# A change to a kernel

A Trainium2 kernel in raw Bass. Each change is traced through the code before it is run; then its result is given, and at the end why.

## The inputs

The reference program's inputs, by name, type and shape:

~~~text
L0_attn_x: float32 [16, 256, 128]
L0_attn_Wq: float32 [128, 128]
L0_attn_Wk: float32 [128, 128]
L0_attn_Wv: float32 [128, 128]
L0_ffn_ln1_w: float32 [128]
L0_ffn_ln1_b: float32 [128]
L0_ffn_ln2_w: float32 [128]
L0_ffn_ln2_b: float32 [128]
L0_ffn_w_qkv: float32 [128, 384]
L0_ffn_b_qkv: float32 [384]
L0_ffn_w_o: float32 [128, 128]
L0_ffn_b_o: float32 [128]
L0_ffn_w_gate: float32 [128, 8]
L0_ffn_w1: float32 [8, 128, 512]
L0_ffn_b1: float32 [8, 512]
L0_ffn_w2: float32 [8, 512, 128]
L0_ffn_b2: float32 [8, 128]
L1_attn_P_q: float32 [16, 128, 64]
L1_attn_P_k: float32 [16, 128, 64]
L1_attn_P_v: float32 [16, 128, 64]
L1_attn_P_o: float32 [16, 128, 64]
L1_ffn_gate_w: float32 [16, 128]
L1_ffn_w1: float32 [16, 128, 256]
L1_ffn_w2: float32 [16, 256, 128]
~~~

## The kernel

This version passes the check below. Parts that the changes do not touch are left out, as marked.

~~~python
from contextlib import ExitStack
import concourse.bass as bass
from concourse import mybir
F32 = mybir.dt.float32
F32R = mybir.dt.float32r
BF16 = mybir.dt.bfloat16
I32 = mybir.dt.int32
U32 = mybir.dt.uint32
ALU = mybir.AluOpType
ACT = mybir.ActivationFunctionType
AX = mybir.AxisListType
ds = bass.ds
# ... lines 13 to 19 stand in the diff
w_turned w_turned_copied pq_turned pq_copied pk_turned pk_copied a_made a_copied po_turned po_copied b1_turned b1_copied
# ... lines 21 to 27 stand in the diff
share_ready v1_ready o1_ready o1_turned o1_copied y_ready y_added out_sent
""".split()
def build(nc, A, out):
    B, S, D = A["L0_attn_x"].shape
    NT = B * S // P
    QT = S // P
# ... lines 34 to 37 left out
    SCALE = 1.0 / float(HD) ** 0.5
# ... lines 39 to 41 left out
    E0, _, F0 = A["L0_ffn_w1"].shape
    E1, _, F1 = A["L1_ffn_w1"].shape
    TOP = 2
    SLOTS = 256
    STEPS0 = NT * P * TOP // SLOTS + E0
    CAP = int(1.25 * NT * P * TOP / E1)
    CT = CAP // P
    ROWS0 = STEPS0 * SLOTS
    ROWS1 = E1 * CAP
    HALF = CAP // 2
    assert S == 256 and D == P and CAP % P == 0 and F0 == 512 and F1 == 256 and ROWS0 % P == 0
    with ExitStack() as ctx:
        def sb(name, shape, dt=F32, into=ctx):
            return into.enter_context(nc.sbuf_tensor(name, shape, dt))
        s = {n: ctx.enter_context(nc.semaphore(n)) for n in SEMAPHORES}
        rows_sent = [ctx.enter_context(nc.semaphore(f"rows_sent{j}")) for j in range(4)]
        m_sent = [ctx.enter_context(nc.semaphore(f"m_sent{j}")) for j in range(4)]
# ... lines 59 to 65 stand in the diff
        X = sb("X", [P, NT, D])
        XN = sb("XN", [P, NT, D])
        YN = sb("YN", [P, NT, D])
        HB = sb("HB", [P, NT, D])
        stats = sb("stats", [P, NT, 6])
        st = sb("st", [P, 6, NT])
        ident = sb("ident", [P, P])
        identb = sb("identb", [P, P], BF16)
        ones = sb("ones", [P, P])
        before = sb("before", [P, P])
# ... lines 76 to 78 left out
        lnw = sb("lnw", [P, 4])
        bqk = sb("bqk", [P, 2])
        bv = sb("bv", [P, D])
# ... lines 82 to 87 stand in the diff
        Pv = sb("Pv", [P, HEADS * DV])
        xs = [sb(f"xs{a}", [P, QT, D]) for a in range(2)]
        xT = [sb(f"xT{a}", [P, S]) for a in range(2)]
        revi = sb("revi", [P, E1], I32)
        rev = sb("rev", [P, E1])
        stepi = sb("stepi", [P, STEPS0], I32)
        stepf = sb("stepf", [P, STEPS0])
        dumpi = sb("dumpi", [P, NT, TOP], I32)
        dump = sb("dump", [P, NT, TOP])
        capi = sb("capi", [P, E1], I32)
        capb = sb("capb", [P, E1])
        top = sb("top", [P, TOP, NT])
        tj = sb("tj", [P, TOP, NT])
        tw = sb("tw", [P, TOP, NT])
        tmp = sb("tmp", [P, 4, NT])
        slot = sb("slot", [P, TOP, NT])
        slot_to = sb("slot_to", [P, TOP, NT], I32)
        slot_from = sb("slot_from", [P, TOP, NT], I32)
        cnt = sb("cnt", [P, 4, E0])
        cnti = sb("cnti", [P, E0], I32)
        emapf = sb("emapf", [P, STEPS0])
# ... lines 109 to 116 stand in the diff
            wraw = sb("wraw", [P, 3, D], F32, early)
            b1raw = sb("b1raw", [E0 * F0 // P, P], F32, early)
            wg1raw = sb("wg1raw", [E1, D], F32, early)
# ... lines 120 to 124 left out
        with ExitStack() as routing:
            LG = sb("LG", [P, NT, E1], F32, routing)
            OH = sb("OH", [P, TOP, NT, E1], F32, routing)
# ... lines 128 to 134 stand in the diff
        with ExitStack() as first:
            nat = [sb(f"nat{a}", [P, 4, S], F32R, first) for a in range(2)]
            rows = [sb(f"rows{j}", [P, GROUPS, 2, S], F32R, first) for j in range(4)]
            va = [sb(f"va{j}", [P, QT, HEADS, 32], F32, first) for j in range(4)]
            negm = [sb(f"negm{a}", [P, QT, HEADS], F32, first) for a in range(2)]
# ... lines 140 to 152 left out
        den = [sb(f"den{p}", [P, QT, HEADS]) for p in range(2)]
        num = [sb(f"num{p}", [P, QT, HEADS]) for p in range(2)]
        share = [sb(f"share{p}", [P, QT, HEADS]) for p in range(2)]
        O1 = sb("O1", [P, HEADS * DV])
# ... lines 157 to 163 stand in the diff
        @block.sync
        def _(sp):
            xv = A["L0_attn_x"].rearrange("b (q p) d -> p (b q) d", p=P)
            step = NT // 4
            for i in range(4):
                sp.dma_start(X[:, i * step:(i + 1) * step, :], xv[:, i * step:(i + 1) * step, :]).then_inc(s["x_loaded"], 16)
            loads = [(wraw[:, i, :], A[n]) for i, n in enumerate(("L0_attn_Wq", "L0_attn_Wk", "L0_attn_Wv"))]
            loads += [(wqkv[1][:, :, :], A["L0_ffn_w_qkv"].rearrange("d (t e) -> d t e", t=3)), (wo[:, :], A["L0_ffn_w_o"])]
            loads += [(lnw[:, i:i + 1], A[n].rearrange("(d a) -> d a", a=1))
                      for i, n in enumerate(("L0_ffn_ln1_w", "L0_ffn_ln1_b", "L0_ffn_ln2_w", "L0_ffn_ln2_b"))]
# ... lines 174 to 179 stand in the diff
                sp.dma_start(dst, src).then_inc(s["w_loaded"], 16)
            assert len(loads) == W_LOADS
            for dst, n in ((praw, "L1_attn_P_q"), (kraw, "L1_attn_P_k"), (oraw, "L1_attn_P_o")):
                sp.dma_start(dst[:, :, :], A[n].rearrange("h d k -> d h k")).then_inc(s["p_loaded"], 16)
            sp.dma_start(Pv[:, :].rearrange("d (h v) -> d h v", h=HEADS), A["L1_attn_P_v"].rearrange("h d v -> d h v")).then_inc(s["p_loaded"], 16)
            sp.wait_ge(s["zero_ready"], 1)
            for table, n in ((xg[0], ROWS0), (xg[1], ROWS1)):
# ... lines 187 to 189 left out
            def stage(pas, q, j):
                q, j = q + j // 4, j % 4
                src = (YN, XN)[pas]
                if not isinstance(q, int) or 4 * q + j >= 2:
                    sp.wait_ge(s["xt_turned"], 4 * q + j - 1)
                sp.dma_start(xs[j % 2][:, :, :], src[:, ds(8 * q + 2 * j - 2 * B * pas, 2), :]).then_inc(xs_staged[j], 16)
# ... lines 196 to 207 left out
            def attention(pas):
# ... lines 209 to 226 left out
                job(q0, 0, 4)
                with sp.Fori(q0, last - 1) as q:
                    for j in range(1, 5):
# ... lines 230 to 248 stand in the diff
            def load_x(i, p):
# ... lines 250 to 259 stand in the diff
                sp.wait_ge(s["e_added"], i + 1)
                sp.dma_start(yg[0][ds(i * SLOTS, SLOTS), :].rearrange("(k p) d -> p k d", p=P), ex[p]["y"][:, 0:2, :]).then_inc(e_stored[p], 16)
            for i in range(2):
                e = expert_of(i)
# ... lines 264 to 283 stand in the diff
                sp.dma_start(xs[p][:, :, :], XN[:, ds(2 * b, 2), :]).then_inc(xs_staged[p], 16)
            stage1(0, 0)
            stage1(1, 1)
            with sp.Fori(0, B // 2 - 1) as h:
                for p in range(2):
                    stage1(2 * h + p + 2, p)
            sp.wait_ge(s["scattered"], 32 * NT * TOP)
            def load_tokens(e, p):
                sp.dma_start(ex[p]["x"][:, :, :], xg[1][ds(e * CAP, CAP), :].rearrange("(k p) d -> p k d", p=P)).then_inc(x_in[p], 16)
            def load_w1(e, p):
                sp.dma_start(ex[p]["w1"][:, 0:F1], A["L1_ffn_w1"][ds(e, 1), :, :].rearrange("a d f -> d (a f)")).then_inc(up_in[p], 16)
            def load_w2(e, p):
                sp.dma_start(ex[p]["w2"][:, 0:F1 // P, :], A["L1_ffn_w2"][ds(e, 1), :, :].rearrange("a (f p) d -> p (a f) d", p=P)).then_inc(down_in[p], 16)
            def store_expert(e, p):
                sp.wait_ge(s["e_added"], STEPS0 + e + 1)
                sp.dma_start(yg[1][ds(e * CAP, CAP), :].rearrange("(k p) d -> p k d", p=P), ex[p]["y"][:, :, :]).then_inc(e_stored[p], 16)
# ... lines 300 to 303 left out
            with sp.Fori(0, E1 // 2 - 1) as h:
                for p in range(2):
                    e = 2 * h + p
                    sp.wait_ge(s["e_turned"], STEPS0 + e + 1)
                    load_tokens(e + 2, p)
                    sp.wait_ge(s["e_hidden"], STEPS0 + e + 1)
# ... lines 310 to 315 left out
            for i in range(4):
                sp.wait_ge(s["combined"], TOP * NT + TOP * step * (i + 1))
                sp.dma_start(ov[:, i * step:(i + 1) * step, :], X[:, i * step:(i + 1) * step, :]).then_inc(s["out_sent"], 16)
            sp.wait_ge(s["out_sent"], 64)
        @block.gpsimd
        def _(pool):
            pool.memset(ident[:, :], 0.0).then_inc(s["ident_zero"], 1)
# ... lines 323 to 336 left out
            pool.iota(revi[:, :], pattern=[[-1, E1]], base=E1, channel_multiplier=0).then_inc(s["consts_made"], 1)
            pool.iota(stepi[:, :], pattern=[[1, STEPS0]], base=0, channel_multiplier=0).then_inc(s["consts_made"], 1)
            pool.iota(dumpi[:, :, :], pattern=[[P * TOP, NT], [1, TOP]], base=ROWS1, channel_multiplier=TOP).then_inc(s["consts_made"], 1)
            pool.iota(capi[:, :], pattern=[[CAP, E1]], base=0, channel_multiplier=0).then_inc(s["consts_made"], 1)
            for j in range(4):
                pool.memset(rows[j][:, :, 0, :].bitcast(F32), 0.0).then_inc(s["rows_init"], 1)
                pool.memset(rows[j][:, :, 1, :].bitcast(F32), 1.0).then_inc(s["rows_init"], 1)
# ... lines 344 to 355 stand in the diff
                        n = TOP * t + k
                        if n >= 4:
                            pool.wait_ge(s["combined"], TOP * NT * l + n - 3)
                        pool.indirect_dma_start(
                            out=got[n % 4][:, :], out_offset=None, in_=yg[l],
# ... lines 361 to 372 stand in the diff
                    pool.wait_ge(s["diag_summed"], n - 1)
                eye = ident[:, :].unsqueeze(1).broadcast_to([P, 4, P])
# ... lines 375 to 385 stand in the diff
        @block.scalar
        def _(act):
            def root(r):
# ... lines 389 to 391 left out
            act.activation(identb[:, :], ident[:, :], ACT.Copy).then_inc(s["consts_made"], 1)
# ... lines 393 to 395 left out
            act.activation(PqT[:, :, :], ps_s.rearrange("p b (c d) -> p (b c) d", d=D), ACT.Copy).then_inc(s["pq_copied"], 1)
            act.wait_ge(s["pk_turned"], 1)
            act.activation(PkT[:, :, :], ps_t.rearrange("p b (c d) -> p (b c) d", d=D), ACT.Copy).then_inc(s["pk_copied"], 1)
            act.wait_ge(s["po_turned"], 1)
            act.activation(PoT[:, :, :], ps_m.rearrange("p b (c d) -> p (b c) d", d=D), ACT.Copy).then_inc(s["po_copied"], 1)
            act.wait_ge(s["a_made"], 1)
            act.activation(AH[:, :, :].rearrange("p (c a) d -> p a c d", a=2), ps[:, 0:4, :].rearrange("p (a b) (c d) -> p a (b c) d", a=2, d=D), ACT.Copy, scale=float(DK) ** 0.5).then_inc(s["a_copied"], 1)
            def exps(n, u, skip=False):
# ... lines 404 to 406 left out
                act.activation(probs[:, u % 2, :, :], ps_t.rearrange("p b (g q) -> p (b g) q", g=2), ACT.Exp,
                               scale=SCALE).then_inc(s["exp_done"], 1)
            def attention(pas):
                q0 = JOBS // 8 * pas
                def copy_o(n):
                    act.wait_ge(s["ot_turned"], n + 1)
                    act.activation(oT[:, :], ps_m[:, 0, 0:S], ACT.Copy).then_inc(s["ot_copied"], 1)
                def job(n, first=False, new=False):
# ... lines 415 to 421 left out
                    act.activation(ctxT[:, :, :], ps_pv.rearrange("p b (c q) -> p (b c) q", c=2), ACT.Copy).then_inc(s["ct_copied"], 1)
                n0 = 4 * q0
                job(n0, True, pas == 0)
                with act.Fori(q0, q0 + JOBS // 8 - 1) as q:
                    for j in range(1, 5):
                        job(4 * q + j)
                for n in range(n0 + JOBS // 2 - 3, n0 + JOBS // 2):
# ... lines 429 to 453 stand in the diff
                if not (isinstance(b, int) and b == 0 and g < 2):
                    act.wait_ge(s["s1_ready"], 4 * b + g - 1)
                act.wait_ge(s["u_ready"], 5 * b + g + 2)
                act.activation(U[g % 2][:, :, :], ps_s.rearrange("p b (c q) -> p (b c) q", c=2), ACT.Copy).then_inc(s["u_copied"], 1)
            def exps1(b, g, p):
                n, gp = 4 * b + g, g % 2
                if not (isinstance(b, int) and b == 0 and g < 2):
# ... lines 461 to 486 left out
            def gelu1(e, p):
                act.wait_ge(s["e_hidden"], STEPS0 + e + 1)
                act.wait_ge(s["e_out"], STEPS0 + e - 1)
                act.activation(ex[p]["g"][:, :, :], ps[:, 2:6, 0:HALF], ACT.Gelu).then_inc(s["e_gelu"], 1)
            with act.Fori(0, E1 // 2) as h:
# ... lines 492 to 494 left out
        def _(dve):
            steps = [0]
            def then(ins):
# ... lines 498 to 507 stand in the diff
                dve.tensor_tensor(st[:, 1, :], me, mo, ALU.subtract).then_inc(s["dve_step"], 1)
                steps[0] += 2
                then(dve.tensor_tensor(st[:, 2, :], ve, vo, ALU.add))
                then(dve.tensor_scalar(st[:, 0, :], st[:, 0, :], 0.5, None, ALU.mult))
                then(dve.scalar_tensor_tensor(out=st[:, 1, :], in0=st[:, 1, :], scalar=0.25, in1=st[:, 1, :], op0=ALU.mult, op1=ALU.mult))
                then(dve.scalar_tensor_tensor(out=st[:, 2, :], in0=st[:, 2, :], scalar=1.0 / D, in1=st[:, 1, :], op0=ALU.mult, op1=ALU.add))
                dve.tensor_scalar(st[:, 3, :], st[:, 2, :], EPS, None, ALU.add).then_inc(s["spread_ready"], 1)
                dve.wait_ge(s["root_ready"], r + 1)
                then(dve.reciprocal(st[:, 5, :], st[:, 4, :]))
                with dve.Fori(0, NT // 8) as h:
                    for k in range(8):
                        t = 8 * h + k
                        dve.tensor_scalar(flat(dst[:, ds(t, 1), :]), flat(src[:, ds(t, 1), :]), st[:, 0, ds(t, 1)], st[:, 5, ds(t, 1)],
                                          ALU.subtract, ALU.mult).then_inc(s[ready], 1)
                dve.wait_ge(s[ready], done)
# ... lines 523 to 525 left out
            dve.wait_ge(s["w_loaded"], 16 * W_LOADS)
# ... lines 527 to 529 left out
            dve.tensor_copy(wg[1][:, :], ps_pv[:, 1, 0:E1]).then_inc(s["w_turned_copied"], 1)
            dve.tensor_copy(b1T[:, :], ps_pv[:, 1, E1:E1 + E0 * F0 // P]).then_inc(s["w_turned_copied"], 1)
# ... lines 532 to 535 left out
            def attention(pas):
                q0 = JOBS // 8 * pas
                def turn(n, p):
                    dve.wait_ge(s["xt_turned"], n + 1)
                    if pas == 1:
                        dve.tensor_copy(xT[p][:, :], ps_m[:, 1, 0:S]).then_inc(s["xt_copied"], 1)
                    else:
                        dve.tensor_scalar(xT[p][:, :], ps_m[:, 1, 0:S], lnw[:, 0:1], lnw[:, 1:2], ALU.mult, ALU.add).then_inc(s["xt_copied"], 1)
                def split(n, j, t):
# ... lines 545 to 547 left out
                    src = ps_m[:, 1, t * S:(t + 1) * S]
                    if pas == 1:
                        dve.tensor_copy(nat[p][:, hi, :], src).then_inc(s["qk_split"], 1)
                        dve.wait_ge(s["qk_split"], 4 * n + 2 * t + 1)
                        dve.tensor_tensor(nat[p][:, lo, :], src, nat[p][:, hi, :].bitcast(F32), ALU.subtract).then_inc(s["qk_split"], 1)
                    else:
                        dve.tensor_scalar(nat[p][:, hi, :], src, bqk[:, t:t + 1], None, ALU.add).then_inc(s["qk_split"], 1)
                        dve.wait_ge(s["qk_split"], 4 * n + 2 * t + 1)
                        dve.scalar_tensor_tensor(out=nat[p][:, lo, :], in0=src, scalar=bqk[:, t:t + 1], in1=nat[p][:, hi, :].bitcast(F32),
                                                 op0=ALU.add, op1=ALU.subtract).then_inc(s["qk_split"], 1)
                def keep_v(n, j):
                    vsrc = ps_m[:, 0, S:2 * S].rearrange("p (k h e) -> p k h e", k=QT, h=HEADS)
                    for k in range(QT):
                        if pas == 1:
                            dve.tensor_copy(va[j % 4][:, k, :, 0:HD], vsrc[:, k]).then_inc(s["v_copied"], 1)
                        else:
                            dve.tensor_tensor(va[j % 4][:, k, :, 0:HD], vsrc[:, k], bv[:, :].rearrange("p (h e) -> p h e", h=HEADS), ALU.add).then_inc(s["v_copied"], 1)
                def reduce(n, p, u):
                    c, ip, sq = u // 4, u // 2 % 2, u % 2
                    dve.wait_ge(s["s_ready"], 8 * n + u + 1)
                    dve.tensor_reduce(negm[p][:, sq, :].rearrange("p (g i) -> p i g", i=4)[:, 2 * ip:2 * ip + 2, 2 * c:2 * c + 2],
                                      ps_s.rearrange("p b (g k) -> p b g k", g=2), AX.X, ALU.max, negate=True).then_inc(s["s_reduced"], 1)
# ... lines 570 to 572 left out
                def normalise(n):
# ... lines 574 to 576 left out
                    for k in range(QT):
# ... lines 578 to 580 left out
                        for c in range(2):
                            dve.tensor_tensor(ok[:, c], wk[:, c, :, :, 0:HD], rk[:, c].unsqueeze(3).broadcast_to([P, 4, 2, HD]),
                                              ALU.mult).then_inc(s["o_ready"], 1)
                def add(n):
                    if pas == 0:
# ... lines 586 to 591 stand in the diff
                        dve.tensor_tensor(x, x, o[:, :, :], ALU.add).then_inc(s["x_added"], 1)
                        dve.wait_ge(s["x_added"], n - B + 1)
                n0 = 4 * q0
                for j in range(3):
# ... lines 596 to 604 left out
                def job(q, j, more, first=False):
# ... lines 606 to 622 left out
                    if pas == 0 and not first:
                        add(n - 1)
                last = q0 + JOBS // 8 - 1
                job(q0, 0, 3, True)
                with dve.Fori(q0, last) as q:
                    for j in range(1, 5):
                        job(q, j, 3)
                for j in range(1, 4):
                    job(last, j, 3 - j)
                normalise(4 * last + 3)
# ... lines 633 to 656 stand in the diff
                if l == 1:
                    dve.tensor_copy(tmp[:, 0, :], LG[:, :, 0]).then_inc(s["odds_ready"], 1)
                    dve.wait_ge(s["odds_ready"], 4)
                    then(dve.tensor_scalar(tb, ta, 1.0, None, ALU.add))
                    then(dve.reciprocal(lg, tb))
                for k in range(TOP):
                    then(dve.tensor_reduce(top[:, k, :], lg, AX.X, ALU.max))
                    then(dve.tensor_tensor(ta, lg, all_experts(top[:, k, :], E), ALU.is_equal))
                    then(dve.tensor_tensor(ta, ta, revb, ALU.mult))
# ... lines 666 to 671 left out
                if l == 0:
                    dve.tensor_tensor(tmp[:, 0, :], top[:, 1, :], top[:, 0, :], ALU.subtract).then_inc(s["odds_ready"], 1)
                dve.tensor_tensor(rk, OH[:, 0, :, 0:E], OH[:, 1, :, 0:E], ALU.add).then_inc(s["sums_ready"], 1)
                dve.wait_ge(s["sums_ready"], 2 * l + 2)
# ... lines 676 to 728 left out
                dve.tensor_copy(tmp[:, 3, :], top[:, 0, :]).then_inc(s["slots_ready"], 1)
                if l == 0:
                    dve.wait_ge(s["odds_ready"], 2)
# ... lines 732 to 742 left out
                dve.tensor_copy(tmp[:, 1, :], tw[:, 1, :]).then_inc(s["weights_ready"], 1)
                dve.wait_ge(s["weights_ready"], l + 1)
            def combine(l):
                with dve.Fori(0, NT // 2) as h:
                    for n in range(4):
                        t, k = n // 2, n % 2
                        x = flat(X[:, ds(2 * h + t, 1), :])
                        dve.wait_ge(gathered[n], 16 * (NT // 2 * l + h + 1))
                        if k:
# ... lines 752 to 757 stand in the diff
            dve.wait_ge(s["x_added"], B)
            then(dve.tensor_tensor(X[:, :, :], X[:, :, :], HB[:, :, :], ALU.add))
            def turn0(i, p):
                dve.wait_ge(s["e_turned"], i + 1)
                if not isinstance(i, int) or i >= 2:
# ... lines 763 to 773 stand in the diff
                turn0(2 + p, p)
                add0(p, p, 0)
            with dve.Fori(1, STEPS0 // 2 - 1) as h:
                for p in range(2):
                    turn0(2 * h + 2 + p, p)
                    add0(2 * h + p, p, h)
# ... lines 780 to 786 stand in the diff
                dve.tensor_copy(xT[p][:, :], ps_s[:, 0, 0:S]).then_inc(s["u_copied"], 1)
            def maxima(b, g):
                n, gp = 4 * b + g, g % 2
                if not (isinstance(n, int) and n < 2):
                    dve.wait_ge(s["exp1_done"], n - 1)
                dve.wait_ge(s["s0_ready"], n + 1)
                dve.tensor_reduce(nm[gp][:, 0, :], ps[:, 2, :].rearrange("p (i k) -> p i k", i=4), AX.X, ALU.max, negate=True).then_inc(s["max0_ready"], 1)
                dve.wait_ge(s["s1_ready"], n + 1)
                dve.tensor_reduce(nm[gp][:, 1, :], ps[:, 3:5, :].rearrange("p b (i k) -> p (b i) k", i=2), AX.X, ALU.max, negate=True).then_inc(s["max1_ready"], 1)
            def diagonal(b, g, p):
                n, gp = 4 * b + g, g % 2
                dve.wait_ge(s["diag_masked"], 2 * n + 2)
                dve.tensor_reduce(num[p][:, :, 4 * g:4 * g + 4], DG[gp][:, :, :, :], AX.X, ALU.add).then_inc(s["diag_summed"], 1)
            def shares(b, p):
# ... lines 801 to 804 left out
                dve.tensor_tensor(share[p][:, :, :], share[p][:, :, :], num[p][:, :, :], ALU.mult).then_inc(s["share_ready"], 1)
                dve.wait_ge(s["share_ready"], b + 1)
            def weigh(b, k, p):
                dve.wait_ge(s["v1_ready"], 2 * b + k + 1)
                dve.tensor_tensor(O1[:, :].rearrange("p (h v) -> p h v", h=HEADS), ps[:, 5:7, :].rearrange("p b (h v) -> p (b h) v", v=DV),
                                  share[p][:, k, :].unsqueeze(2).broadcast_to([P, HEADS, DV]), ALU.mult).then_inc(s["o1_ready"], 1)
            def copy_o(b, k):
                dve.wait_ge(s["o1_turned"], 2 * b + k + 1)
                dve.tensor_copy(O1T[:, :, :], ps[:, 5:7, :].rearrange("p b (c t) -> p (b c) t", t=P)).then_inc(s["o1_copied"], 1)
            def add_y(b, k):
                dve.wait_ge(s["y_ready"], 2 * b + k + 1)
                x = flat(X[:, ds(2 * b + k, 1), :])
                dve.tensor_tensor(x, ps[:, 7, 0:D], x, ALU.add).then_inc(s["y_added"], 1)
# ... lines 818 to 852 left out
            dve.wait_ge(s["y_added"], QT * B)
            def turn1(e, p):
                dve.wait_ge(s["e_turned"], STEPS0 + e + 1)
                dve.tensor_copy(ex[p]["xT"][:, :], ps[:, 0:2, :].rearrange("p b n -> p (b n)")[:, 0:CAP]).then_inc(s["e_copied"], 1)
            def add1(e, p, h):
                dve.wait_ge(s["e_out"], STEPS0 + e + 1)
                dve.wait_ge(e_stored[p], 16 * (STEPS0 // 2) + 16 * h)
                dve.tensor_copy(ex[p]["y"][:, :, :], ps[:, 6:8, :].rearrange("p b (k d) -> p (b k) d", d=D)[:, 0:CT, :]).then_inc(s["e_added"], 1)
# ... lines 861 to 870 left out
        def _(pe):
            pe.wait_ge(s["ident_ready"], 1)
            pe.wait_ge(s["w_loaded"], 16 * W_LOADS)
# ... lines 874 to 877 left out
            pe.transpose(ps_pv[:, 1, E1:E1 + nb], b1raw[:, :], ident[0:nb, 0:nb]).then_inc(s["w_turned"], 1)
            pe.wait_ge(s["p_loaded"], 64)
            for raw, bank, ready in ((praw, 0, "pq_turned"), (kraw, 2, "pk_turned"), (oraw, 6, "po_turned")):
                for c in range(HEADS // 2):
                    last = pe.transpose(ps[:, bank + c // 4, (c % 4) * D:(c % 4 + 1) * D], raw[:, 2 * c:2 * c + 2, :].rearrange("p a k -> p (a k)"), ident[:, :])
                last.then_inc(s[ready], 1)
# ... lines 884 to 893 left out
            def attention(pas):
# ... lines 895 to 962 left out
                def job(q, j, more, first=False):
# ... lines 964 to 967 left out
                    for u in range(UNITS):
# ... lines 969 to 975 left out
                        if u == 0:
                            if first:
                                projected(n0 + 3)
                            elif pas == 0 and not (isinstance(n, int) and n == 1):
                                pe.wait_ge(s["h_added"], n - 1)
# ... lines 981 to 1020 left out
                if pas == 0:
                    pe.wait_ge(s["h_added"], n)
                else:
                    pe.wait_ge(s["o_ready"], 4 * n)
                turn_c(n)
                if pas == 0:
# ... lines 1027 to 1050 stand in the diff
                pe.matmul(ps[:, 5, 0:NT * E], ones[:, :], chosen, start=True, stop=True).then_inc(s["sums_ready"], 1)
            pe.wait_ge(s["rows_init"], 12)
            attention(0)
            pe.wait_ge(s["h_added"], B)
            pe.wait_ge(s["consts_made"], 9)
            route(0)
            pe.wait_ge(s["slots_ready"], 1)
            attention(1)
            pe.wait_ge(s["x_added"], B)
            def turn(i, p, h):
                pe.wait_ge(x_in[p], 16 * h + 16)
                if not isinstance(i, int) or i >= 2:
                    pe.wait_ge(s["e_copied"], i - 1)
                for k in range(2):
# ... lines 1065 to 1071 stand in the diff
                for f in range(F0 // P):
                    last = pe.matmul(ps[:, 2 * p + f // 2, (f % 2) * SLOTS:(f % 2 + 1) * SLOTS], ex[p]["w1"][:, f * P:(f + 1) * P],
# ... lines 1074 to 1080 stand in the diff
                for k in range(2):
                    for f in range(F0 // P):
                        last = pe.matmul(ps[:, 6 + p, k * D:(k + 1) * D], ex[p]["g"][:, f, k * P:(k + 1) * P], ex[p]["w2"][:, f, :],
                                         start=(f == 0), stop=(f == F0 // P - 1))
# ... lines 1085 to 1098 left out
            half = STEPS0 // 2 - 1
# ... lines 1100 to 1103 left out
            pe.wait_ge(s["slots_ready"], 2)
# ... lines 1105 to 1116 left out
            def scores1(b, g, p):
# ... lines 1118 to 1122 left out
                pe.matmul(ps[:, 2, :], identb[:, :], tri0[:, :, :], start=False, stop=True).then_inc(s["s0_ready"], 1)
# ... lines 1124 to 1176 left out
            for k in range(QT):
                values1(B - 1, k, 1)
                turn_o(B - 1, k)
                output1(B - 1, k)
            pe.wait_ge(s["exp1_done"], 4 * B)
            half = STEPS0 // 2
            def turn_e(e, p, h):
                pe.wait_ge(x_in[p], 16 * half + 16 * h + 16)
                for k in range(CT):
# ... lines 1186 to 1192 stand in the diff
                    for c in range(2):
                        last = pe.matmul(ps[:, 2 + 2 * f + c, 0:HALF], ex[p]["w1"][:, f * P:(f + 1) * P], ex[p]["xT"][:, c * HALF:(c + 1) * HALF],
# ... lines 1195 to 1201 stand in the diff
                for k in range(CT):
                    for f in range(F1 // P):
                        last = pe.matmul(ps[:, 6 + k // 4, (k % 4) * D:(k % 4 + 1) * D], act_of[:, f, k * P:(k + 1) * P], ex[p]["w2"][:, f, :],
# ... lines 1205 to 1207 left out
            with pe.Fori(0, E1 // 2 - 1) as h:
# ... lines 1209 to 1236 left out
~~~

## The check

Each version is built for the chip and then run in the instruction-level simulator with its race detector on. The run must end, and the outputs must be finite and agree with the reference within bounds. A version can fail by a data race, a semaphore race, a deadlock, NaN or inf, wrong values, a read of memory that it has not written, or a refusal by the build. The simulator fills memory that was never written with NaN and refuses most reads of bytes that still belong to an earlier tile. The race detector takes semaphore waits and drains, with what follows from them, as order. Queue order serves between TensorE's matmuls and transposes, except in the row-tile case below; on another engine it does not order a compute instruction's write after an earlier compute instruction's read, whatever the distance. It also counts as data races, when nothing orders them, two engines on one PSUM bank and 32-partition quadrant, reads included; two matmuls from different row tiles of one tiling mode into one bank and quadrant; and two Pool instructions in which different Q7 cores both read or both write the same 16 partitions, the cores being counted from each operand's start partition. A wait on an engine's compute instruction covers its earlier compute instructions. Most reads of SBUF or PSUM bytes last written under another tensor's name are refused, padding included.

## Change 1, to the kernel above

~~~diff
--- before.py
+++ after.py
@@ -13,7 +13,7 @@
 P = 128
 EPS = 1e-5
 NEVER = -1e38
-W_LOADS = 16
+W_LOADS = 17
 SEMAPHORES = """
 x_loaded w_loaded p_loaded moe_w_loaded ident_zero ident_ready consts_made zero_ready tables_zeroed dve_step
 stats_taken spread_ready root_ready xn_ready yn_ready hb_ready
@@ -21,7 +21,7 @@
 xt_turned xt_copied qkv_done qk_split v_copied
 s_ready s_reduced m_turned m_copied st_ready exp_done pv_done ct_copied ct_turned rec_done o_ready
 ot_turned ot_copied wo_done h_added x_added rows_init
-rt_staged0 rt_staged1 rt_turned rt_copied rt_logits rt_kept odds_ready sums_ready slots_ready weights_ready
+rt_turned rt_copied rt_logits rt_kept odds_ready sums_ready slots_ready weights_ready
 scattered x_in0 x_in1 up_in0 up_in1 down_in0 down_in1 e_turned e_copied e_hidden e_gelu e_out e_added e_stored0 e_stored1
 gathered0 gathered1 gathered2 gathered3 combined base_added
 u_ready u_copied s0_ready s1_ready max0_ready max1_ready exp0_done exp1_done diag_masked diag_summed
@@ -59,7 +59,6 @@
         xs_staged = [ctx.enter_context(nc.semaphore(f"xs_staged{j}")) for j in range(4)]
         x_in, up_in, down_in = ([s[f"{n}{p}"] for p in range(2)] for n in ("x_in", "up_in", "down_in"))
         e_stored = [s["e_stored0"], s["e_stored1"]]
-        rt_staged = [s["rt_staged0"], s["rt_staged1"]]
         gathered = [s[f"gathered{k}"] for k in range(4)]
         xg = [nc.dram_tensor("xg0", (ROWS0, D), F32).ap(), nc.dram_tensor("xg1", (ROWS1 + NT * P * TOP, D), F32).ap()]
         yg = [nc.dram_tensor("yg0", (ROWS0, D), F32).ap(), nc.dram_tensor("yg1", (ROWS1, D), F32).ap()]
@@ -82,6 +81,7 @@
         bo = sb("bo", [P, D])
         wqkv = [sb(f"wqkv{a}", [P, 3, D]) for a in range(2)]
         b1T = sb("b1T", [P, E0 * F0 // P])
+        b2all = sb("b2all", [P, E0, D])
         wg = [sb("wg0", [P, E0]), sb("wg1", [P, E1])]
         AH = sb("AH", [P, HEADS, D])
         PoT = sb("PoT", [P, HEADS // 2, D])
@@ -109,8 +109,7 @@
         emap = sb("emap", [P, STEPS0], I32)
         def expert_buffers(into):
             return [dict(x=sb(f"ex{p}", [P, CT, D], F32, into), w1=sb(f"ew1{p}", [P, F0], F32, into),
-                         w2=sb(f"ew2{p}", [P, F0 // P, D], F32, into), b1=sb(f"eb1{p}", [P, F0 // P], F32, into),
-                         b2=sb(f"eb2{p}", [P, D], F32, into), xT=sb(f"exT{p}", [P, CAP], F32, into),
+                         w2=sb(f"ew2{p}", [P, F0 // P, D], F32, into), xT=sb(f"exT{p}", [P, CAP], F32, into),
                          y=sb(f"ey{p}", [P, CT, D], F32, into)) for p in range(2)]
         with ExitStack() as early:
             zeros = sb("zeros", [P, 2048], F32, early)
@@ -128,7 +127,6 @@
             RK = sb("RK", [P, NT, E1], F32, routing)
             TA = sb("TA", [P, NT, E1], F32, routing)
             TB = sb("TB", [P, NT, E1], F32, routing)
-            xr = [sb(f"xr{p}", [P, 4, D], F32, routing) for p in range(2)]
             rT = [sb(f"rT{p}", [P, 4 * P], F32, routing) for p in range(2)]
         ex = expert_buffers(ctx)
         got = [sb(f"got{k}", [P, D]) for k in range(4)]
@@ -157,7 +155,6 @@
         O1T = sb("O1T", [P, HEADS // 2, P])
         ps = ctx.enter_context(nc.psum_tensor("ps", [P, 8, 512], F32))
         ps_s, ps_t, ps_pv, ps_m = ps[:, 0:2, :], ps[:, 2:4, :], ps[:, 4:6, :], ps[:, 6:8, :]
-        LAYER = [dict(E=E0, src=YN), dict(E=E1, src=XN)]
         def flat(ap):
             return ap.rearrange("p a d -> p (a d)")
         block = ctx.enter_context(nc.Block())
@@ -174,6 +171,7 @@
             loads += [(bqk[:, t:t + 1], A["L0_ffn_b_qkv"][t * D:(t + 1) * D].rearrange("(e a) -> e a", a=1)) for t in range(2)]
             loads += [(bv[:, :], A["L0_ffn_b_qkv"][2 * D:3 * D].rearrange("(a e) -> a e", a=1).broadcast_to([P, D])),
                       (bo[:, :], A["L0_ffn_b_o"].rearrange("(a e) -> a e", a=1).broadcast_to([P, D])),
+                      (b2all[:, :, :], A["L0_ffn_b2"].rearrange("(a e) d -> a e d", a=1).broadcast_to([P, E0, D])),
                       (b1raw[:, :], A["L0_ffn_b1"].rearrange("e (f p) -> (e f) p", p=P)),
                       (wg[0][:, :], A["L0_ffn_w_gate"]), (wg1raw[:, :], A["L1_ffn_gate_w"])]
             for dst, src in loads:
@@ -230,19 +228,9 @@
                         job(q, j, 4)
                 for j, more in ((1, 4), (2, 4), (3, 4), (4, 3), (5, 2), (6, 1)):
                     job(last - 1, j, more)
-            def route(l):
-                def pair(i):
-                    for p in range(2):
-                        if not (isinstance(i, int) and l == 0):
-                            sp.wait_ge(s["rt_turned"], NT // 4 * l + 2 * i)
-                        sp.dma_start(xr[p][:, :, :], LAYER[l]["src"][:, ds(8 * i + 4 * p, 4), :]).then_inc(rt_staged[p], 16)
-                pair(0)
-                with sp.Fori(1, NT // 8) as i:
-                    pair(i)
             sp.wait_ge(s["yn_ready"], NT)
             attention(0)
             sp.wait_ge(s["yn_ready"], 2 * NT)
-            route(0)
             attention(1)
             sp.wait_ge(s["scattered"], 16 * NT * TOP)
             sp.wait_ge(s["weights_ready"], 1)
@@ -250,10 +238,8 @@
                 sp.dma_start(ex[p]["x"][:, 0:2, :], xg[0][ds(i * SLOTS, SLOTS), :].rearrange("(k p) d -> p k d", p=P)).then_inc(x_in[p], 16)
             def load_up(e, p):
                 sp.dma_start(ex[p]["w1"][:, :], A["L0_ffn_w1"][ds(e, 1), :, :].rearrange("a d f -> d (a f)")).then_inc(up_in[p], 16)
-                sp.dma_start(ex[p]["b1"][:, :], b1T[:, ds(e * (F0 // P), F0 // P)]).then_inc(up_in[p], 16)
             def load_down(e, p):
                 sp.dma_start(ex[p]["w2"][:, :, :], A["L0_ffn_w2"][ds(e, 1), :, :].rearrange("a (f p) d -> p (a f) d", p=P)).then_inc(down_in[p], 16)
-                sp.dma_start(ex[p]["b2"][:, :], A["L0_ffn_b2"][ds(e, 1), :].broadcast_to([P, D])).then_inc(down_in[p], 16)
             def expert_of(i):
                 return sp.value_load(emap[0:1, ds(i, 1)], min_val=0, max_val=E0 - 1)
             def store_step(i, p):
@@ -264,20 +250,29 @@
                 load_x(i, i)
                 load_up(e, i)
                 load_down(e, i)
-            with sp.Fori(0, STEPS0 // 2 - 1) as h:
-                for p in range(2):
-                    i = 2 * h + p
+            def next_loads(i, p, up=True, x=True, down=True):
+                if up:
                     e = expert_of(i + 2)
-                    sp.wait_ge(s["e_turned"], i + 1)
-                    load_x(i + 2, p)
-                    sp.wait_ge(s["e_gelu"], i + 1)
+                    sp.wait_ge(s["e_hidden"], i + 1)
                     load_up(e, p)
-                    store_step(i, p)
-                    load_down(e, p)
+                e = expert_of(i + 1)
+                store_step(i - 1, 1 - p)
+                if x:
+                    load_x(i + 3, 1 - p)
+                if down:
+                    load_down(e, 1 - p)
+            e = expert_of(2)
+            sp.wait_ge(s["e_hidden"], 1)
+            load_x(2, 0)
+            load_up(e, 0)
+            with sp.Fori(0, STEPS0 // 2 - 2) as h:
+                for p in (1, 0):
+                    next_loads(2 * h + 2 - p, p)
+            next_loads(STEPS0 - 3, 1, x=False)
+            next_loads(STEPS0 - 2, 0, up=False, x=False)
             store_step(STEPS0 - 2, 0)
             store_step(STEPS0 - 1, 1)
             sp.wait_ge(s["xn_ready"], 2 * NT)
-            route(1)
             def stage1(b, p):
                 if not isinstance(b, int):
                     sp.wait_ge(s["u_ready"], 5 * b - 9)
@@ -344,12 +339,11 @@
                 pool.memset(va[j][:, :, :, :], 0.0).then_inc(s["ident_zero"], 1)
                 pool.wait_ge(s["ident_zero"], 5 + j)
                 pool.memset(va[j][:, :, :, HD:HD + 1], 1.0).then_inc(s["rows_init"], 1)
-            def scatter(l, rows_of):
-                for t in range(NT):
-                    for k in range(TOP):
-                        pool.indirect_dma_start(
-                            out=xg[l], out_offset=bass.IndirectOffsetOnAxis(ap=slot_to[:, k, t:t + 1].bitcast(U32), axis=0),
-                            in_=rows_of[:, t, :], in_offset=None).then_inc(s["scattered"], 16)
+            def scatter(l, rows_of, n):
+                t, k = n // TOP, n % TOP
+                pool.indirect_dma_start(
+                    out=xg[l], out_offset=bass.IndirectOffsetOnAxis(ap=slot_to[:, k, t:t + 1].bitcast(U32), axis=0),
+                    in_=rows_of[:, t, :], in_offset=None).then_inc(s["scattered"], 16)
             def gather(l):
                 for t in range(NT):
                     for k in range(TOP):
@@ -361,12 +355,12 @@
                             in_offset=bass.IndirectOffsetOnAxis(ap=slot_from[:, k, t:t + 1].bitcast(U32), axis=0)).then_inc(gathered[n % 4], 16)
             pool.wait_ge(s["tables_zeroed"], 160)
             pool.wait_ge(s["slots_ready"], 1)
-            scatter(0, YN)
+            for n in range(TOP * NT):
+                scatter(0, YN, n)
             for p in range(2):
                 pool.wait_ge(e_stored[p], 16 * (STEPS0 // 2))
             gather(0)
             pool.wait_ge(s["slots_ready"], 2)
-            scatter(1, XN)
             def diagonal(n, p):
                 pool.wait_ge(s["exp0_done"], n + 1)
                 if not (isinstance(n, int) and n < 2):
@@ -375,11 +369,9 @@
                 pool.tensor_tensor(DG[p][:, 0], EX0[p][:, :, :], eye, ALU.mult).then_inc(s["diag_masked"], 1)
                 pool.wait_ge(s["exp1_done"], n + 1)
                 pool.tensor_tensor(DG[p][:, 1], EX1[p][:, :, P:2 * P], eye, ALU.mult).then_inc(s["diag_masked"], 1)
-            diagonal(0, 0)
-            diagonal(1, 1)
-            with pool.Fori(1, 2 * B) as h:
-                for p in range(2):
-                    diagonal(2 * h + p, p)
+            for n in range(4 * B):
+                diagonal(n, n % 2)
+                scatter(1, XN, n)
             for p in range(2):
                 pool.wait_ge(e_stored[p], 16 * (STEPS0 // 2 + E1 // 2))
             gather(1)
@@ -429,25 +421,38 @@
                     job(n)
                 if pas == 0:
                     copy_o(n0 + JOBS // 2 - 1)
+            def route(l):
+                for n in range(NT // 4):
+                    act.wait_ge(s["rt_turned"], NT // 4 * l + n + 1)
+                    if n >= 2:
+                        act.wait_ge(s["rt_logits"], NT // 4 * l + n - 1)
+                    if l == 0:
+                        act.activation(rT[n % 2][:, :], ps[:, n % 2, :], ACT.Identity, scale=lnw[:, 2:3], bias=lnw[:, 3:4]).then_inc(s["rt_copied"], 1)
+                    else:
+                        act.activation(rT[n % 2][:, :], ps[:, n % 2, :], ACT.Copy).then_inc(s["rt_copied"], 1)
             attention(0)
             root(2)
+            route(0)
             act.wait_ge(s["odds_ready"], 1)
             act.activation(tmp[:, 1, :], tmp[:, 0, :], ACT.Exp).then_inc(s["odds_ready"], 1)
             attention(1)
             def gelu0(i, p):
+                e = act.value_load(emap[0:1, ds(i, 1)], min_val=0, max_val=E0 - 1)
                 act.wait_ge(s["e_hidden"], i + 1)
                 if not isinstance(i, int) or i >= 2:
                     act.wait_ge(s["e_out"], i - 1)
                 for f in range(F0 // P):
                     last = act.activation(ex[p]["g"][:, f, 0:SLOTS], ps[:, 2 * p + f // 2, (f % 2) * SLOTS:(f % 2 + 1) * SLOTS],
-                                          ACT.Gelu_apprx_tanh, bias=ex[p]["b1"][:, f:f + 1])
+                                          ACT.Gelu_apprx_tanh, bias=b1T[:, ds(e * (F0 // P) + f, 1)])
                 last.then_inc(s["e_gelu"], 1)
+            act.wait_ge(s["weights_ready"], 1)
             gelu0(0, 0)
             gelu0(1, 1)
             with act.Fori(1, STEPS0 // 2) as h:
                 for p in range(2):
                     gelu0(2 * h + p, p)
             root(3)
+            route(1)
             act.wait_ge(s["odds_ready"], 3)
             act.activation(TA[:, :, :], LG[:, :, :], ACT.Exp, scale=-1.0).then_inc(s["odds_ready"], 1)
             def copy_u(b, g):
@@ -498,10 +503,13 @@
                 steps[0] += 1
                 ins.then_inc(s["dve_step"], 1)
                 dve.wait_ge(s["dve_step"], steps[0])
-            def layer_norm(r, src, dst, ready, done):
-                with dve.Fori(0, NT // 8) as h:
-                    for k in range(8):
-                        dve.bn_stats(flat(stats[:, ds(8 * h + k, 1), :]), flat(src[:, ds(8 * h + k, 1), :])).then_inc(s["stats_taken"], 1)
+            def take_stats(src, t):
+                dve.bn_stats(flat(stats[:, ds(t, 1), :]), flat(src[:, ds(t, 1), :])).then_inc(s["stats_taken"], 1)
+            def layer_norm(r, src, dst, ready, done, taken=False):
+                if not taken:
+                    with dve.Fori(0, NT // 8) as h:
+                        for k in range(8):
+                            take_stats(src, 8 * h + k)
                 dve.wait_ge(s["stats_taken"], NT * (r + 1))
                 me, mo, ve, vo = (stats[:, :, k] for k in (1, 4, 2, 5))
                 dve.tensor_tensor(st[:, 0, :], me, mo, ALU.add).then_inc(s["dve_step"], 1)
@@ -586,6 +594,9 @@
                         dve.wait_ge(s["wo_done"], n + 1)
                         h = HB[:, ds(2 * n, 2), :]
                         dve.tensor_tensor(h, ps_m[:, 0, S:2 * S].rearrange("p (k d) -> p k d", k=QT), h, ALU.add).then_inc(s["h_added"], 1)
+                        dve.wait_ge(s["h_added"], n + 1)
+                        for k in range(QT):
+                            take_stats(HB, 2 * n + k)
                     else:
                         dve.wait_ge(s["o_ready"], 4 * n + 4)
                         x = X[:, ds(2 * n - 2 * B, 2), :]
@@ -633,24 +644,17 @@
                 add(4 * last + 3)
             attention(0)
             dve.wait_ge(s["h_added"], B)
-            layer_norm(2, HB, YN, "yn_ready", 2 * NT)
+            layer_norm(2, HB, YN, "yn_ready", 2 * NT, taken=True)
             def all_tiles(ap):
                 return ap.unsqueeze(1).broadcast_to([P, NT, ap.shape[-1]])
             def all_experts(ap, E):
                 return ap.unsqueeze(2).broadcast_to([P, NT, E])
             def route(l):
-                L, E = LAYER[l], LAYER[l]["E"]
+                E = (E0, E1)[l]
                 r0 = NT // 4 * l
-                with dve.Fori(0, NT // 8) as i:
-                    for p in range(2):
-                        n = r0 + 2 * i + p
-                        dve.wait_ge(s["rt_turned"], n + 1)
-                        if l == 0:
-                            dve.tensor_scalar(rT[p][:, :], ps[:, p, :], lnw[:, 2:3], lnw[:, 3:4], ALU.mult, ALU.add).then_inc(s["rt_copied"], 1)
-                        else:
-                            dve.tensor_copy(rT[p][:, :], ps[:, p, :]).then_inc(s["rt_copied"], 1)
-                        dve.wait_ge(s["rt_logits"], n + 1)
-                        dve.tensor_copy(LG[:, ds(8 * i + 4 * p, 4), 0:E], ps[:, 2 + p, 0:4 * E].rearrange("p (k e) -> p k e", k=4)).then_inc(s["rt_kept"], 1)
+                for n in range(NT // 4):
+                    dve.wait_ge(s["rt_logits"], r0 + n + 1)
+                    dve.tensor_copy(LG[:, 4 * n:4 * n + 4, 0:E], ps[:, 2 + n % 2, 0:4 * E].rearrange("p (k e) -> p k e", k=4)).then_inc(s["rt_kept"], 1)
                 dve.wait_ge(s["rt_kept"], r0 + NT // 4)
                 lg, ta, tb, rk = (t[:, :, 0:E] for t in (LG, TA, TB, RK))
                 revb = all_tiles(rev[:, E1 - E:E1])
@@ -752,6 +756,9 @@
                             dve.wait_ge(s["combined"], TOP * NT * l + 4 * h + n)
                         dve.scalar_tensor_tensor(out=x, in0=got[n][:, :], scalar=tw[:, k, ds(2 * h + t, 1)], in1=x,
                                                  op0=ALU.mult, op1=ALU.add).then_inc(s["combined"], 1)
+                        if k and l == 0:
+                            dve.wait_ge(s["combined"], TOP * NT * l + 4 * h + n + 1)
+                            take_stats(X, 2 * h + t)
                 dve.wait_ge(s["combined"], TOP * NT * (l + 1))
             route(0)
             attention(1)
@@ -763,11 +770,12 @@
                     dve.wait_ge(s["e_hidden"], i - 1)
                 dve.tensor_scalar(ex[p]["xT"][:, 0:SLOTS], ps[:, 4 + p, 0:SLOTS], lnw[:, 2:3], lnw[:, 3:4], ALU.mult, ALU.add).then_inc(s["e_copied"], 1)
             def add0(i, p, h):
+                e = dve.value_load(emap[0:1, ds(i, 1)], min_val=0, max_val=E0 - 1)
                 dve.wait_ge(s["e_out"], i + 1)
                 if not isinstance(h, int) or h:
                     dve.wait_ge(e_stored[p], 16 * h)
                 dve.tensor_tensor(ex[p]["y"][:, 0:2, :], ps[:, 6 + p, 0:SLOTS].rearrange("p (k d) -> p k d", k=2),
-                                  ex[p]["b2"][:, :].unsqueeze(1).broadcast_to([P, 2, D]), ALU.add).then_inc(s["e_added"], 1)
+                                  b2all[:, ds(e, 1), :].broadcast_to([P, 2, D]), ALU.add).then_inc(s["e_added"], 1)
             turn0(0, 0)
             turn0(1, 1)
             for p in range(2):
@@ -780,7 +788,7 @@
             add0(STEPS0 - 2, 0, STEPS0 // 2 - 1)
             add0(STEPS0 - 1, 1, STEPS0 // 2 - 1)
             combine(0)
-            layer_norm(3, X, XN, "xn_ready", 2 * NT)
+            layer_norm(3, X, XN, "xn_ready", 2 * NT, taken=True)
             route(1)
             def turn_l1(b, p):
                 dve.wait_ge(s["u_ready"], 5 * b + 1)
@@ -1027,24 +1035,26 @@
                     turn_o(n)
                     output(n)
             def route(l):
-                L, E = LAYER[l], LAYER[l]["E"]
+                E = (E0, E1)[l]
                 r0 = NT // 4 * l
-                def pair(i):
-                    for p in range(2):
-                        n = r0 + 2 * i + p
-                        pe.wait_ge(rt_staged[p], 16 * (NT // 8 * l + i) + 16)
-                        if not (isinstance(i, int) and l == 0):
-                            pe.wait_ge(s["rt_kept"], r0 + 2 * i)
-                        for k in range(4):
-                            last = pe.transpose(ps[:, p, k * P:(k + 1) * P], xr[p][:, k, :], ident[:, :])
-                        last.then_inc(s["rt_turned"], 1)
-                        pe.wait_ge(s["rt_copied"], n + 1)
-                        for k in range(4):
-                            last = pe.matmul(ps[:, 2 + p, k * E:(k + 1) * E], rT[p][:, k * P:(k + 1) * P], wg[l][:, :], start=True, stop=True)
-                        last.then_inc(s["rt_logits"], 1)
-                pair(0)
-                with pe.Fori(1, NT // 8) as i:
-                    pair(i)
+                src, ready = ((YN, "yn_ready"), (XN, "xn_ready"))[l]
+                def turn_rows(n):
+                    pe.wait_ge(s[ready], NT + 4 * n + 4)
+                    if n >= 2:
+                        pe.wait_ge(s["rt_copied"], r0 + n - 1)
+                    for k in range(4):
+                        last = pe.transpose(ps[:, n % 2, k * P:(k + 1) * P], src[:, 4 * n + k, :], ident[:, :])
+                    last.then_inc(s["rt_turned"], 1)
+                turn_rows(0)
+                for n in range(NT // 4):
+                    if n + 1 < NT // 4:
+                        turn_rows(n + 1)
+                    pe.wait_ge(s["rt_copied"], r0 + n + 1)
+                    if n >= 2:
+                        pe.wait_ge(s["rt_kept"], r0 + n - 1)
+                    for k in range(4):
+                        last = pe.matmul(ps[:, 2 + n % 2, k * E:(k + 1) * E], rT[n % 2][:, k * P:(k + 1) * P], wg[l][:, :], start=True, stop=True)
+                    last.then_inc(s["rt_logits"], 1)
                 pe.wait_ge(s["sums_ready"], 2 * l + 1)
                 chosen = RK[:, :, 0:E]
                 pe.matmul(ps[:, 4, 0:NT * E], before[:, :], chosen, start=True, stop=True)
@@ -1065,7 +1075,7 @@
                     last = pe.transpose(ps[:, 4 + p, k * P:(k + 1) * P], ex[p]["x"][:, k, :], ident[:, :])
                 last.then_inc(s["e_turned"], 1)
             def hidden(i, p, h):
-                pe.wait_ge(up_in[p], 32 * h + 32)
+                pe.wait_ge(up_in[p], 16 * h + 16)
                 pe.wait_ge(s["e_copied"], i + 1)
                 if not isinstance(i, int) or i >= 2:
                     pe.wait_ge(s["e_gelu"], i - 1)
@@ -1074,7 +1084,7 @@
                                      ex[p]["xT"][:, 0:SLOTS], start=True, stop=True)
                 last.then_inc(s["e_hidden"], 1)
             def result(i, p, h):
-                pe.wait_ge(down_in[p], 32 * h + 32)
+                pe.wait_ge(down_in[p], 16 * h + 16)
                 pe.wait_ge(s["e_gelu"], i + 1)
                 if not isinstance(i, int) or i >= 2:
                     pe.wait_ge(s["e_added"], i - 1)
@@ -1186,7 +1196,7 @@
                     last = pe.transpose(ps[:, k // 4, (k % 4) * P:(k % 4 + 1) * P], ex[p]["x"][:, k, :], ident[:, :])
                 last.then_inc(s["e_turned"], 1)
             def hidden1(e, p, h):
-                pe.wait_ge(up_in[p], 32 * half + 16 * h + 16)
+                pe.wait_ge(up_in[p], 16 * half + 16 * h + 16)
                 pe.wait_ge(s["e_copied"], STEPS0 + e + 1)
                 pe.wait_ge(s["e_gelu"], STEPS0 + e)
                 for f in range(F1 // P):
@@ -1195,7 +1205,7 @@
                                          start=True, stop=True)
                 last.then_inc(s["e_hidden"], 1)
             def result1(e, p, h):
-                pe.wait_ge(down_in[p], 32 * half + 16 * h + 16)
+                pe.wait_ge(down_in[p], 16 * half + 16 * h + 16)
                 pe.wait_ge(s["e_gelu"], STEPS0 + e + 1)
                 pe.wait_ge(s["e_added"], STEPS0 + e)
                 act_of = ex[p]["g"][:, :, :].rearrange("p (f c) n -> p f (c n)", c=2)
~~~

### Trace

1. Hunks in diff order.
- W_LOADS goes from 16 to 17. Semaphores rt_staged0/1 and their list go.
- New SBUF tensor b2all [P, E0, D]. eb1/eb2 leave the expert buffers, xr leaves the routing stack, LAYER goes.
- SP gets one more load (b2all), loses route(l), and loses the b1 and b2 copies, so up_in and down_in rise by 16 per load.
- The SP step loop is rebuilt as next_loads, with a peeled start and two peeled ends.
- Pool scatter takes one n. Layer 1's scatters interleave with the unrolled diagonals.
- ACT gains route(l), which writes rT from PSUM banks 0 and 1. gelu0 takes its bias from b1T at a loaded index.
- DVE takes stats early in add and combine, its route loses the rT copies, and add0 reads b2all.
- PE route transposes from YN/XN directly. The up_in and down_in thresholds are halved.

2. W_LOADS. One tuple is added to `loads`, and `assert len(loads) == W_LOADS` goes from 16 to 17. DVE and PE wait 16 * W_LOADS, so b2all is landed for DVE before add0. Its broadcast is on the DRAM source side. ACT reads lnw and b1T. For lnw it has first waited on rt_turned from PE, which waited on w_loaded. b1T comes from a DVE copy that DVE completes long before the e_hidden counts. Both reads are ordered.

3. Early statistics. In add for pas 0 the h_added increment n+1 is waited on before `take_stats(HB, 2 * n + k)`, so the read follows the write. B calls of QT = 2 make NT increments, so stats_taken reaches 3 * NT for r = 2, the value waited on. In combine, the second-slot trips (n = 1 and 3) take tiles 2h and 2h+1 after combined reaches 4h+n+1, giving 4 * NT for r = 3. The stats rows overwritten were last read by the previous layer_norm, whose steps are waited on through dve_step. The counts agree.

4. Route on PE and ACT. n = 0: turn_rows(0) fills bank 0 after yn_ready NT+4. turn_rows(1) fills bank 1. PE then waits rt_copied 1 and writes bank 2. n = 1: turn_rows(2) rewrites bank 0 after rt_copied r0+1, so ACT's read is over. ACT's write of rT[0] for n = 2 waits rt_logits r0+1, so PE's read is over. Bank 2's reuse at n = 2 waits rt_kept r0+1. A last trip has no turn_rows and the same waits. ACT on banks 0/1 and DVE on 2/3 never share a bank. Deadlock here? ACT reaches route(0) after root(2), which layer_norm(2) needs; the order is right. No cycle appears.

5. rT lies in the routing stack, whose bytes the expert buffers may reuse. Does ACT's rT write in route(1) run into expert traffic? rt_turned needs xn_ready, which follows combine(0), whose gathers follow `pool.wait_ge(e_stored[p], 16 * (STEPS0 // 2))`. Layer 0's expert work is over by then. The earlier aliasing with the start-up buffers has its deciding lines left out.

6. Pool. `for n in range(4 * B)` against TOP * NT = 2 * 2B: equal, so every layer 1 scatter is issued and 32 * NT * TOP is still reached.

7. up_in: each load_up now adds 16, and hidden waits 16h+16. down_in is the same. Loads of up: steps 0, 1, then 2 in the peel, then i+2 for i from 1 to STEPS0-3, giving 3 to STEPS0-1. All are present. Loads of down: 0, 1, then i+1 for i from 1 to STEPS0-2, giving 2 to STEPS0-1. All are present.

8. Now x by the same count. The range(2) loop loads 0 and 1. The peel has `load_x(2, 0)`. The loop is `next_loads(2 * h + 2 - p, p)` with p = 1 first:
- h = 0, p = 1: i = 1, `load_x(i + 3, 1 - p)` is load_x(4, 0).
- h = 0, p = 0: i = 2, load_x(5, 1).
- h = 1: i = 3 and 4, loading 6 and 7.
- Last trip h = STEPS0//2 - 3: i up to STEPS0-4, loading STEPS0-1.
- Both tails pass x=False.
So the loads are 0, 1, 2, 4, 5, and so on. Step 3 is never loaded: i = 0 would have done it, and the peel standing for i = 0 carries no such line. Side 1 gets one load fewer than STEPS0 // 2.

9. Does step 3 then consume step 5's rows, or stop? turn's line is `pe.wait_ge(x_in[p], 16 * h + 16)`. The calls are in left-out lines the diff does not touch; the second use of side 1 needs h = 1, so 32. The layer 1 base `16 * half` with half = STEPS0 // 2 confirms one load per step and side. x_in[1] stands at 16 after step 1's load. The next increment is load_x(5, 1) in next_loads(2, 0). Before it SP runs `store_step(i - 1, 1 - p)` = store_step(1, 1), which waits e_added >= 2, that is, add0(1).

10. DVE order: turn0(0), turn0(1), then p = 0: turn0(2), add0(0); p = 1: turn0(3), add0(1). turn0(3) waits e_turned >= 4, the increment of PE's turn(3). PE's turn(3) waits x_in[1] >= 32. That needs SP's load_x(5, 1), held behind e_added >= 2, which is add0(1), queued after turn0(3) on DVE. The cycle is closed: SP on DVE, DVE on PE, PE on SP. No other instruction increments x_in[1] before then, since load_tokens comes later in SP's stream.

11. Is anything before this point a race? load_x(4, 0) overwrites step 2's rows. e_added >= 1 means add0(0), which follows turn0(2) with its e_turned >= 3 wait, so the reader is done. load_up(3) into w1[1] waits e_hidden 2. load_down(2, 0) follows e_added 1, after e_out 1. load_x(2, 0) after e_hidden 1 follows turn(0). These are ordered. emap is read on ACT after weights_ready 1 and on DVE after its own wait.

12. Space: b2all adds E0 * 512 bytes per partition while eb1, eb2 and xr leave. The total cannot be formed from the printed lines.

13. Weighing. The one certain fault is the missing load of step 3's rows, met on every schedule in the layer 0 expert loop. It should show as a stop rather than wrong numbers, since the load that could stand in for it waits on the very step it would feed. A build refusal over space, or an aliasing race in unseen lines, remains only possible. The forecast is a deadlock.

Verdict before the run: it deadlocks (chance of passing: 3 in 100).

### Result

The version deadlocked.

~~~text
DeadlockException: Deadlock detected!
simulate(): machine quiescent with 5 timeline(s) still parked — deadlock:
  Core 0: SP waits for DVE, DVE waits for PE, PE waits for SP.
  The program has branches, so an instruction said to be still to come may never run.
  Core 0: SP is stuck at I-10522 (FusedRegOps, just before kernel.py:247): e_added (Sem170) is 1 and must be >= 2. DVE I-5720 (TensorTensor, kernel.py:777) would add 1, but comes 6 instructions after I-5708, where DVE is stuck; 8 more instructions would add to it.
  Core 0: DVE is stuck at I-5708 (EventSemaphore, just before kernel.py:771): e_turned (Sem165) is 3 and must be >= 4. PE I-9647 (Matmult, kernel.py:1075) would add 1, but comes 2 instructions after I-9645, where PE is stuck; 6 more instructions would add to it.
  Core 0: PE is stuck at I-9645 (EventSemaphore, just before kernel.py:1075): x_in1 (Sem160) is 16 and must be >= 32. SP I-970 (DMACopy, kernel.py:238) would add 16, but comes 3 instructions after I-10522, where SP is stuck; 2 more instructions would add to it.
  Core 0: PL is stuck at I-1396 (EventSemaphore, just before kernel.py:353): e_stored0 (Sem171) is 16 and must be >= 320. SP I-911 (DMACopy, kernel.py:247) adds 16 on each pass of its loop, and SP is stuck in that loop at I-10522; 4 more instructions would add to it.
  Core 0: ACT is stuck at I-3242 (EventSemaphore, just before kernel.py:445): e_hidden (Sem167) is 3 and must be >= 4. PE I-9677 (Matmult, kernel.py:1083) would add 1, but comes 20 instructions after I-9645, where PE is stuck; 6 more instructions would add to it.
~~~

## Trying a fix

Steps 8 to 10 found this: PE stands before turn(3) with x_in1 at 16 of 32, DVE at e_turned 3 of 4, SP at e_added 1 of 2. A repair can load step 3's rows in the peel, after e_turned 2 frees that buffer.

~~~diff
--- before.py
+++ after.py
@@ -266,4 +266,6 @@
             load_x(2, 0)
             load_up(e, 0)
+            sp.wait_ge(s["e_turned"], 2)
+            load_x(3, 1)
             with sp.Fori(0, STEPS0 // 2 - 2) as h:
                 for p in (1, 0):
~~~

Side 1 now gets steps 1, 3, 5 and so on, one load for each wait of 16 * h + 16. The new wait needs only turn(1), whose rows are already requested, so it closes no cycle; it also orders the overwrite and the second increment after PE's use. The risk is a later fault the stop hid: the interleaved layer 1 scatters, route(1) or its reuse of expert bytes. These read as ordered, so passing is likely. Chance of passing: 83 in 100.

The patched version passed the check.

The run confirms the cure: the added `load_x(3, 1)` breaks the cycle and the whole version ends with values in bounds, though it was not run on a chip. `sp.wait_ge(s["e_turned"], 2)` restores the guard that the old loop gave this load, so no part of the change is given up. Whether `e_hidden` >= 1 already covered turn(1) rests on PE calls left out; no run tested the load without its wait. That the new wait closes no cycle rests on those calls too, since what PE queues ahead of turn(1) is not printed; the passing run bears it out. The load need not stand in the peel, as the try has it: the failing run reached `e_added` 1 and `e_hidden` 3 without step 3's rows, so a later place in SP's queue, before `store_step(1, 1)`, could also feed the wait; only the peel was run.

## Why change 1 failed

The rule comes from the code: an increment that a wait counts may not be queued behind work that needs that wait. Before the change, the old loop's `load_x(i + 2, p)` at i = 1 fetched step 3's rows, held by its own wait for `e_turned` of 2 and by SP's earlier waits for step 0, none of which needs those rows. A chip would hang as well: the Trainium skill's page on debugging hangs lists an unsatisfiable set of semaphore waits as a cause. Not run there.

The trace in hindsight. The forecast was right; steps 8, 9 and 10 decided it, and they hold.

Step 9 inferred the h of turn's second use on side 1 from calls that are left out; the message's threshold confirms it. Step 12 could not form the space total, and the built program settles that the version fits. Step 5 left the aliasing with the start-up buffers open; the failing run reported no race before it stopped, and the patched version, with only the load and its wait added, passed the check.

To carry over. When a loop of prefetches is rotated or peeled, list the step numbers that each kind of load receives, separately for each buffer side, and compare the counts with the consumer's thresholds; every load of the trip that a peel replaces must be issued in the peel or elsewhere, ahead of any wait in its queue that depends on it.
